# A change to a kernel

A Trainium2 kernel in raw Bass. Each change is traced through the code before it is run; then its result is given, and at the end why.

## The inputs

From the reference program:

~~~python
kernel_name = 'mk_cond_seq_d2_seqx_r4_13ce27'
~~~

The reference program's inputs, by name, type and shape:

~~~text
x: float32 [16, 256, 256]
cond_1024: float32 [16, 256]
mask_BxSxSx11_ik0: int32 [16, 256, 256, 11]
L0_cond_W_self: float32 [256, 512]
L0_cond_b_self: float32 [256]
L0_cond_w_bias: float32 [11]
L0_cond_b_bias: float32 []
L0_cond_Wq: float32 [2, 256, 256]
L0_cond_bq: float32 [2, 256]
L0_cond_Wk: float32 [2, 256, 256]
L0_cond_bk: float32 [2, 256]
L0_cond_Wout: float32 [2, 16, 16, 256]
L0_cond_bout: float32 [2, 256]
L1_cond_mat_qkv_w: float32 [768, 256]
L1_cond_q_bias: float32 [256]
L1_cond_v_bias: float32 [256]
L1_cond_scale_mul: float32 [1, 16, 1, 1]
L1_cond_proj_w: float32 [256, 256]
L1_cond_proj_b: float32 [256]
L1_cond_ada_w: float32 [1536, 256]
L1_cond_ada_b: float32 [1536]
L1_cond_fc1_w: float32 [1024, 256]
L1_cond_fc1_b: float32 [1024]
L1_cond_fc2_w: float32 [256, 1024]
L1_cond_fc2_b: float32 [256]
~~~

## The kernel

This version passes the check below. Parts that the changes do not touch are left out, as marked.

~~~python
from contextlib import ExitStack
import concourse.bass as bass
from concourse import mybir
from concourse.alu_op_type import AluOpType as ALU
F32 = mybir.dt.float32
BF16 = mybir.dt.bfloat16
I32 = mybir.dt.int32
ACT = mybir.ActivationFunctionType
AX_X = mybir.AxisListType.X
P = 128
B, N, F = 16, 256, 256
T = N // P
C2 = F // P
H, HD = 16, 16
HT = P // HD
# ... lines 16 to 20 left out
NORM_EPS2 = 1e-24
MAX_SCALE_MUL = 4.605170185988092
SEED = 1597463007.0
SLOT = 16
NSLOT = 6
KROWS = NSLOT * SLOT
Q_PARTS = (0, 0, 0, 1, 1, 2)
K_PARTS = (0, 1, 2, 0, 1, 0)
def ge(eng, sem, value):
    if not isinstance(value, int) or value > 0:
        eng.wait_ge(sem, value)
# ... lines 32 to 45 left out
def build(nc, t):
    with ExitStack() as top:
        def alloc(scope, name, shape, dt=F32):
            return scope.enter_context(nc.sbuf_tensor(name, shape, dt))
        def sems(scope, *names):
            return [scope.enter_context(nc.semaphore(n)) for n in names]
        ps = top.enter_context(nc.psum_tensor("ps", [P, 8, 512], F32))
# ... lines 53 to 64 left out
        ada = alloc(top, "ada", [P, 6 * C2, B])
        bias_qk = alloc(top, "bias_qk", [P, 2 * F])
        b_v = alloc(top, "b_v", [P, C2])
        b_proj = alloc(top, "b_proj", [P, C2])
        b_fc1 = alloc(top, "b_fc1", [P, DFF // P])
        b_fc2 = alloc(top, "b_fc2", [P, C2])
        head_scale = alloc(top, "head_scale", [P, H])
        late_weights, = sems(top, "late_weights")
        LATE = 9 * 16
        with ExitStack() as graph:
# ... lines 75 to 85 left out
            with ExitStack() as setup:
# ... lines 87 to 101 left out
                (consts_set, first_in, ada_in, kv_in, small_in, exp_made, sig_made, silu_made, cond_mm,
                 cond_out, sum20_mm, nz_made, cond20_made, feat20_mm, feat20_made, kv_mm, kv_out,
                 ada_mm, ada_out, chain) = sems(
# ... lines 105 to 124 left out
                def _(pool):
# ... lines 126 to 134 left out
                    nc.gpsimd.affine_select(out=head_of_row[:], in_=head_of_row[:], compare_op=ALU.is_ge, fill=0.0,
                                            base=0, pattern=[[-HD, HT]], channel_multiplier=1).then_inc(chain, 1)
                    pool.wait_ge(chain, 3)
                    nc.gpsimd.affine_select(out=head_of_row[:], in_=head_of_row[:], compare_op=ALU.is_ge, fill=0.0,
                                            base=HD - 1, pattern=[[HD, HT]], channel_multiplier=-1).then_inc(consts_set, 1)
# ... lines 140 to 142 left out
                def _(act):
# ... lines 144 to 152 left out
                    nc.scalar.activation(exp_neg[:], condT[:], ACT.Exp, scale=-1.0).then_inc(exp_made, 1)
                    for dst, src in ((w_qkv, t["w_qkvT"]), (w_proj, t["w_projT"]), (w_fc1, t["w_fc1T"]),
                                     (w_fc2, t["w_fc2T"])):
                        act.dma_start(dst[:], src.rearrange("(k p) n -> p k n", p=P)).then_inc(late_weights, 16)
                    for dst, src in ((b_v, t["b_v"]), (b_proj, t["b_proj"]), (b_fc1, t["b_fc1"]), (b_fc2, t["b_fc2"])):
                        act.dma_start(dst[:], src).then_inc(late_weights, 16)
                    act.wait_ge(small_in, 9 * 16)
                    act.wait_ge(chain, 4)
                    nc.scalar.activation(head_scale[:], scale_in[:], ACT.Exp).then_inc(exp_made, 1)
                    for c in range(2 * C2):
                        act.wait_ge(kv_mm, 2 * c + 1)
                        nc.scalar.activation(k_all[:, c, :], ps[:, 4, 0:B * M], ACT.Identity,
                                             bias=b_k[:, c // C2, c % C2:c % C2 + 1]).then_inc(kv_out, 1)
                        act.wait_ge(kv_mm, 2 * c + 2)
                        nc.scalar.activation(v_all[:, c, :], ps[:, 5, 0:B * M], ACT.Copy).then_inc(kv_out, 1)
                @block.vector
                def _(dve):
                    nc.vector.memset(bias_qk[:, F:2 * F], 0.0).then_inc(late_weights, 16)
# ... lines 171 to 173 left out
                    nc.vector.tensor_scalar(b_q[:], b_q[:], float(HD) ** -0.5, None, ALU.mult).then_inc(chain, 1)
                    nc.vector.tensor_tensor(b_out_sum[:], b_out[:, 0, :], b_out[:, 1, :], ALU.add).then_inc(chain, 1)
                    dve.wait_ge(exp_made, 1)
                    nc.vector.tensor_scalar(sig[:], exp_neg[:], 1.0, None, ALU.add).then_inc(sig_made, 1)
# ... lines 178 to 180 left out
                    nc.vector.tensor_tensor(silu[:], condT[:], sig[:], ALU.mult).then_inc(silu_made, 1)
                    dve.wait_ge(cond_mm, 1)
                    nc.vector.tensor_copy(q_cond[:], ps[:, 0, 0:C2 * B].rearrange("p (k b) -> p k b", b=B)).then_inc(cond_out, 1)
                    dve.wait_ge(sum20_mm, 1)
                    nc.vector.tensor_scalar(nz20[:], ps[:, 1, 0:B * M], 0.0, None, ALU.not_equal).then_inc(nz_made, 1)
                    dve.wait_ge(nz_made, 1)
                    dve.wait_ge(cond_out, 1)
                    for k in range(C2):
                        nc.vector.tensor_tensor(cond20[:, k, :].rearrange("p (b m) -> p b m", m=M),
                                                nz20[:].rearrange("p (b m) -> p b m", m=M),
                                                q_cond[:, k, :].unsqueeze(2).broadcast_to([P, B, M]), ALU.mult).then_inc(cond20_made, 1)
                    dve.wait_ge(cond20_made, C2)
                    dve.wait_ge(feat20_mm, 1)
                    for k in range(C2):
                        nc.vector.scalar_tensor_tensor(out=feat20[:, k, :], in0=ps[:, 2 + k, 0:B * M], scalar=b_self[:, k:k + 1],
                                                       in1=cond20[:, k, :], op0=ALU.add, op1=ALU.add).then_inc(feat20_made, 1)
                    dve.wait_ge(ada_mm, 1)
                    for j in range(6 * C2):
                        scaled = 2 * C2 <= j < 4 * C2
                        nc.vector.tensor_scalar(ada[:, j, :], ps[:, 6, j * B:(j + 1) * B], b_ada[:, j:j + 1],
                                                1.0 if scaled else 0.0, ALU.add, ALU.add).then_inc(ada_out, 1)
# ... lines 202 to 235 left out
            graph_block(nc, graph, t, alloc, sems, ps, dict(
                x_res=x_res, ident=ident, ones=ones, head_of_row=head_of_row, w_x=w_x, w_q=w_q, b_self=b_self, b_q=b_q,
                b_out_sum=b_out_sum, w_label=w_label, b_label=b_label, q_cond=q_cond, k_all=k_all, v_all=v_all))
        with ExitStack() as attention:
            attention_block(nc, attention, t, alloc, sems, ps, dict(
                x_res=x_res, ident=ident, ident_b=ident_b, neg_half=neg_half, ln_eps=ln_eps, zero=zero, w_qkv=w_qkv, w_proj=w_proj, ada=ada,
                bias_qk=bias_qk, b_v=b_v, b_proj=b_proj, head_scale=head_scale, late_weights=late_weights, LATE=LATE))
        with ExitStack() as ffn:
            ffn_block(nc, ffn, t, alloc, sems, ps, dict(
                x_res=x_res, ident=ident, neg_half=neg_half, ln_eps=ln_eps, zero=zero, w_fc1=w_fc1, w_fc2=w_fc2, ada=ada, b_fc1=b_fc1, b_fc2=b_fc2))
def halves(ps, bank):
    return ps[:, bank, :].rearrange("p (a n) -> p a n", a=2)
def graph_block(nc, scope, t, alloc, sems, ps, g):
# ... lines 249 to 252 left out
    xT = alloc(scope, "xT", [P, 2, C2, N])
    x_in = alloc(scope, "x_in", [P, 2, T, F])
    adj = alloc(scope, "adj", [P, 2, E2 * L], I32)
    weighted = alloc(scope, "weighted", [P, E2 * L])
    count = alloc(scope, "count", [P, E2])
# ... lines 258 to 260 left out
    nz = alloc(scope, "nz", [P, N])
    cond = alloc(scope, "cond", [P, C2, N])
    qT = alloc(scope, "qT", [P, 2, 2, C2, N])
    k_blocks = alloc(scope, "k_blocks", [P, 2, 2 * C2, HT, M])
    v_masked = alloc(scope, "v_masked", [P, 2 * C2, HT, M])
    v_blocks = alloc(scope, "v_blocks", [G4, 2, H // 2, 64])
    scores = alloc(scope, "scores", [P, 2, 2, T, H, M])
    row_max = alloc(scope, "row_max", [P, 2, T, H])
    total = alloc(scope, "row_sum", [P, 2, T, H])
    inverse = alloc(scope, "row_inverse", [P, 2, T, H])
    weightT = alloc(scope, "weightT", [G4, 2, T, 4, P])
    outT = alloc(scope, "outT", [P, C2, N])
    xT_in, x_arrived, adj_in = (sems(scope, f"{n}_even", f"{n}_odd") for n in ("xT_in", "x_in_arrived", "adj_in"))
    (sums_mm, nz_made, cond_made, feat_mm, feat_out, q_mm, q_out, kb_made, vm_made, vt_mm,
     vb_made, cnt_made, lab_w, lab_made, neg_made, edge_made, aff_mm, aff_out, max_made, shifted, exp_made,
     sum_made, rec_made, norm_made, wT_mm, wT_out, pv_mm, outT_made, out_mm, x_made) = sems(
        scope, "sums_mm", "nz_made_g", "cond_made", "feat_mm", "feat_out", "q_mm", "q_out",
        "kb_made", "vm_made", "vt_mm", "vb_made", "cnt_made", "lab_w", "lab_made", "neg_made", "edge_made",
        "aff_mm", "aff_out", "max_made", "shifted", "exp_made_g", "sum_made", "rec_made", "norm_made", "wT_mm", "wT_out",
        "pv_mm", "outT_made", "out_mm", "x_made")
    block = scope.enter_context(nc.Block())
    def feat_at(b):
        return x_res[:, bass.ds(b * T, T), :]
    @block.sync
    def _(sp):
        def turn(f, b, c, par):
            if f is not None:
                ge(sp, feat_mm, f - 1)
                sp.dma_start(xT[:, par], t["xT"][:, bass.ds(f * N, N)].rearrange("(k p) n -> p k n", p=P)).then_inc(xT_in[par], 16)
                ge(sp, lab_w, f - 1)
                ge(sp, cnt_made, f - 1)
                sp.dma_start(adj[:, par].rearrange("p (t e) -> p t e", t=T),
                             t["adj"][bass.ds(f * N, N), :].rearrange("(t p) e -> p t e", p=P)).then_inc(adj_in[par], 16)
            if b is not None:
                ge(sp, x_made, b - 1)
                sp.dma_start(x_in[:, 1 - par], t["x"][bass.ds(b * N, N), :].rearrange("(t p) f -> p t f", p=P)
# ... lines 297 to 299 left out
    def _(pool):
        own = head_of_row[:].unsqueeze(2).broadcast_to([P, HT, M])
        def shift(b, par, d):
            pool.wait_ge(max_made, 2 * b + d + 1)
            nc.gpsimd.tensor_tensor(scores[:, par, d], scores[:, par, d], row_max[:, d].unsqueeze(3).broadcast_to([P, T, H, M]),
                                    ALU.subtract).then_inc(shifted, 1)
        def normalise(b, par, d):
            pool.wait_ge(rec_made, 2 * b + d + 1)
            nc.gpsimd.tensor_tensor(scores[:, par, d], scores[:, par, d], inverse[:, d].unsqueeze(3).broadcast_to([P, T, H, M]),
                                    ALU.mult).then_inc(norm_made, 1)
        def turn(f, b, c, par):
            if b is not None:
                ge(pool, vt_mm, 2 * b)
                for k in range(2 * C2):
                    nc.gpsimd.tensor_tensor(v_masked[:, k], v_all[:, k, bass.ds(b * M, M)].unsqueeze(1).broadcast_to([P, HT, M]),
                                            own, ALU.mult).then_inc(vm_made, 1)
                shift(b, 1 - par, 0)
            if f is not None:
                ge(pool, aff_mm, 2 * (f - 1))
                for k in range(2 * C2):
                    nc.gpsimd.tensor_tensor(k_blocks[:, par, k], k_all[:, k, bass.ds(f * M, M)].unsqueeze(1).broadcast_to([P, HT, M]),
                                            own, ALU.mult).then_inc(kb_made, 1)
# ... lines 322 to 327 left out
    def _(act):
# ... lines 329 to 331 left out
        def take_queries(f, par, d):
            act.wait_ge(q_mm, 2 * f + d + 1)
            for k in range(C2):
                nc.scalar.activation(qT[:, par, d, k, :], halves(ps, 2 + d)[:, k, :], ACT.Identity,
                                     bias=b_q[:, d, k:k + 1], scale=float(HD) ** -0.5).then_inc(q_out, 1)
        def take_weights(c, d):
            act.wait_ge(wT_mm, 2 * c + d + 1)
            ge(act, pv_mm, c)
            nc.scalar.activation(weightT[:, d], ps[0:G4, 6:8, :].rearrange("p t (c n) -> p t c n", c=4),
                                 ACT.Copy).then_inc(wT_out, 1)
        def turn(f, b, c, par):
            if f is not None:
                act.wait_ge(nz_made, f + 1)
                ge(act, feat_out, f)
                for k in range(C2):
                    nc.scalar.activation(cond[:, k, :], nz[:], ACT.Identity, bias=b_self[:, k:k + 1],
                                         scale=q_cond[:, k, bass.ds(f, 1)]).then_inc(cond_made, 1)
# ... lines 349 to 353 left out
            if b is not None:
# ... lines 355 to 357 left out
                nc.scalar.activation(v_blocks[:, 1 - par], ps[0:G4, 0, :].rearrange("p (c v) -> p c v", v=64),
                                     ACT.Copy).then_inc(vb_made, 1)
# ... lines 360 to 365 left out
    def _(dve):
        def raw_scores(b, par, d):
# ... lines 368 to 370 left out
            for tt in range(T):
                nc.vector.tensor_tensor(
                    scores[:, par, d, tt], ps[:, 4 + tt, 0:H * M].rearrange("p (h m) -> p h m", m=M),
                    edge_bias[:, par, tt, d, :].unsqueeze(1).broadcast_to([P, H, M]), ALU.add).then_inc(aff_out, 1)
            dve.wait_ge(aff_out, T * (2 * b + d + 1))
            nc.vector.tensor_reduce(row_max[:, d], scores[:, par, d], AX_X, ALU.max).then_inc(max_made, 1)
        def nonzero(f):
            dve.wait_ge(sums_mm, f + 1)
            ge(dve, cond_made, C2 * f)
            nc.vector.tensor_scalar(nz[:], halves(ps, 4)[:, 0, :], 0.0, None, ALU.not_equal).then_inc(nz_made, 1)
        def features(f):
            dve.wait_ge(feat_mm, f + 1)
            dve.wait_ge(cond_made, C2 * (f + 1))
            nc.vector.tensor_tensor(feat_at(f), halves(ps, 1), cond[:], ALU.add).then_inc(feat_out, 1)
        def label_products(f, par):
            dve.wait_ge(adj_in[par], loads(f, par))
            edges = adj[:, par].rearrange("p (e l) -> p e l", l=L)
            nc.vector.tensor_reduce(count[:], edges, AX_X, ALU.add).then_inc(cnt_made, 1)
            nc.vector.tensor_tensor(weighted[:].rearrange("p (e l) -> p e l", l=L), edges,
                                    w_label[:].unsqueeze(1).broadcast_to([P, E2, L]), ALU.mult).then_inc(lab_w, 1)
        def label_sums(f, par):
            dve.wait_ge(cnt_made, f + 1)
            nc.vector.tensor_scalar(no_edge[:], count[:], 0.0, NEG, ALU.is_le, ALU.mult).then_inc(neg_made, 1)
            dve.wait_ge(lab_w, f + 1)
            nc.vector.tensor_reduce(label_bias[:], weighted[:].rearrange("p (e l) -> p e l", l=L), AX_X,
                                    ALU.add).then_inc(lab_made, 1)
        def edge_biases(f, par):
            dve.wait_ge(neg_made, f + 1)
            dve.wait_ge(lab_made, f + 1)
            nc.vector.scalar_tensor_tensor(out=edge_bias[:, par].rearrange("p t d m -> p (t d m)"), in0=label_bias[:],
                                           scalar=b_label[:, 0:1], in1=no_edge[:], op0=ALU.add, op1=ALU.add).then_inc(edge_made, 1)
        def sums(b, par, d):
            dve.wait_ge(exp_made, 2 * b + d + 1)
            nc.vector.tensor_reduce(total[:, d], scores[:, par, d], AX_X, ALU.add).then_inc(sum_made, 1)
            dve.wait_ge(sum_made, 2 * b + d + 1)
            nc.vector.reciprocal(inverse[:, d], total[:, d]).then_inc(rec_made, 1)
        def take_output(c):
            dve.wait_ge(pv_mm, c + 1)
            ge(dve, out_mm, c)
            for k in range(C2):
                nc.vector.scalar_tensor_tensor(out=outT[:, k, :], in0=halves(ps, 1)[:, k, :], scalar=b_out_sum[:, k:k + 1],
                                               in1=feat_at(c)[:, k, :], op0=ALU.add, op1=ALU.add).then_inc(outT_made, 1)
        def residual(c, par):
# ... lines 414 to 416 left out
            nc.vector.scalar_tensor_tensor(
                out=x_res[:, bass.ds(c * T, T), :].rearrange("p t f -> p (t f)"), in0=ps[:, 0, :], scalar=0.0,
                in1=x_in[:, par].rearrange("p t f -> p (t f)"), op0=ALU.max, op1=ALU.add).then_inc(x_made, 1)
# ... lines 420 to 443 left out
    def _(pe):
        def raw_scores(b, par, d):
# ... lines 446 to 448 left out
            if d == 0:
                pe.wait_ge(nz_made, B if following(b) is None else b + 2)
# ... lines 451 to 454 left out
            for tt in range(T):
                for k in range(C2):
                    mm = nc.tensor.matmul(ps[:, 4 + tt, k * HT * M:(k + 1) * HT * M], qT[:, par, d, k, tt * P:(tt + 1) * P],
                                          k_blocks[:, par, C2 * d + k].rearrange("p h m -> p (h m)"), start=True, stop=True)
            mm.then_inc(aff_mm, 1)
        def row_sums(f, par):
            pe.wait_ge(xT_in[par], loads(f, par))
            ge(pe, aff_out, 2 * T * (f - 1))
            for k in range(C2):
                mm = nc.tensor.matmul(halves(ps, 4)[:, 0, :], ones[:], xT[:, par, k, :], start=(k == 0), stop=(k == C2 - 1))
            mm.then_inc(sums_mm, 1)
        def features(f, par):
            ge(pe, outT_made, C2 * (f - 2))
            for m in range(C2):
                for k in range(C2):
                    mm = nc.tensor.matmul(halves(ps, 1)[:, m, :], w_x[:, k, m * P:(m + 1) * P], xT[:, par, k, :],
                                          start=(k == 0), stop=(k == C2 - 1))
            mm.then_inc(feat_mm, 1)
        def queries(f, d):
            pe.wait_ge(feat_out, f + 1)
            ge(pe, q_out, 2 * C2 * f)
            for m in range(C2):
                for k in range(C2):
                    mm = nc.tensor.matmul(halves(ps, 2 + d)[:, m, :], w_q[:, d, k, m * P:(m + 1) * P], feat_at(f)[:, k, :],
# ... lines 479 to 495 left out
        def output_channels(c, par, fronts):
# ... lines 497 to 499 left out
            for m in range(C2):
                for d in range(2):
                    for j in range(2):
                        mm = nc.tensor.matmul(halves(ps, 1)[64 * j:64 * j + 64, m, :], v_blocks[:, par, 2 * (C2 * d + m) + j, :],
# ... lines 504 to 513 left out
        def turn(f, b, c, par):
# ... lines 515 to 529 left out
            if c is not None:
                output_channels(c, par, B if f is None else f + 1)
            if f is not None:
                queries(f, 1)
            if c is not None:
                output_tokens(c, B if b is None else b + 1)
        turns(turn, pe, 3)
def norm_stats(nc, x_res, b, stats, stats_made):
    for tt in range(T):
        nc.vector.bn_stats(stats[:, tt, :], x_res[:, bass.ds(b * T + tt, 1), :].rearrange("p a f -> p (a f)")).then_inc(stats_made, 1)
def norm_moments(nc, stats, mean_var, mv_made):
    for tt in range(T):
        nc.vector.bn_aggr(mean_var[:, tt, :], stats[:, tt, :]).then_inc(mv_made, 1)
def norm_root(pool, nc, b, mean_var, g, var_eps, rstd, mv_made, eps_made, rstd_made):
    pool.wait_ge(mv_made, T * (b + 1))
    nc.gpsimd.tensor_tensor(var_eps[:], mean_var[:, :, 1], g["ln_eps"][:], ALU.add).then_inc(eps_made, 1)
    pool.wait_ge(eps_made, b + 1)
    nc.gpsimd.tensor_tensor(rstd[:], var_eps[:], g["neg_half"][:], ALU.pow).then_inc(rstd_made, 1)
def attention_block(nc, scope, t, alloc, sems, ps, g):
    x_res, ident, ident_b = g["x_res"], g["ident"], g["ident_b"]
    w_qkv, w_proj, ada, bias_qk = g["w_qkv"], g["w_proj"], g["ada"], g["bias_qk"]
    b_v, b_proj, head_scale = g["b_v"], g["b_proj"], g["head_scale"]
    HH = T * 2 * H
    parts_dram = nc.dram_tensor("parts_dram", (2, HT, 3, HD, C2 * N), BF16, kind="Internal").ap()
    stats = alloc(scope, "stats", [P, T, 6])
    mean_var = alloc(scope, "mean_var", [P, T, 2])
# ... lines 556 to 558 left out
    x1T = alloc(scope, "x1T", [P, 2, C2, N])
    qk = alloc(scope, "qk", [P, T, 2 * F])
    squares = alloc(scope, "squares", [P, T, 2 * F])
    sum_sq = alloc(scope, "sum_sq", [P, HH])
    minus_half = alloc(scope, "minus_half", [P, HH])
    root = [alloc(scope, f"root{i}", [P, HH]) for i in range(2)]
    root_sq = alloc(scope, "root_sq", [P, HH])
    root_err = alloc(scope, "root_err", [P, HH])
    qkn = alloc(scope, "qkn", [P, T, 2 * F])
    parts = alloc(scope, "parts", [P, 2, 3, C2 * N], BF16)
    rest = alloc(scope, "rest", [P, 2, C2 * N])
    q_stack = alloc(scope, "q_stack", [KROWS + 1, 2, H, N], BF16)
    k_stack = alloc(scope, "k_stack", [KROWS + 1, 2, H, N], BF16)
    v_ones = alloc(scope, "v_ones", [P, 2, T, H, 2 * HD])
    neg_max = alloc(scope, "neg_max", [P, T, H], BF16)
    neg_maxT = alloc(scope, "neg_maxT", [HT, 2, N], BF16)
    probsT = alloc(scope, "probsT", [P, 4, 1024])
    o_sumsT = alloc(scope, "o_sumsT", [P, 2, 2 * N])
    denom = alloc(scope, "denom", [P, T, H])
# ... lines 578 to 595 stand in the diff
            if f is None:
                return
            ge(sp, stack_in, f * (9 * 16))
            for part, made in enumerate((high_made, mid_made, low_made)):
                for w in range(2):
                    sp.wait_ge(made, 2 * f + w + 1)
                    sp.dma_start(parts_dram[w, :, part], parts[:, w, part]).then_inc(parts_out, 16)
            sp.wait_ge(parts_out, 6 * 16 * (f + 1))
            ge(sp, st_mm, f * 8 - 8)
# ... lines 605 to 608 left out
            for slot, part in enumerate(Q_PARTS):
                sp.dma_start(rows(q_stack, slot, 1), whole(0, part, 1)).then_inc(stack_in, 16)
            for slot, n in ((0, 3), (3, 2), (5, 1)):
                sp.dma_start(rows(k_stack, slot, n), whole(1, 0, n)).then_inc(stack_in, 16)
        turns(turn, sp, 4)
    @block.gpsimd
    def _(pool):
        nc.gpsimd.memset(v_ones[:], 1.0).then_inc(consts, 1)
        pool.wait_ge(consts, 1)
        nc.gpsimd.memset(k_stack[KROWS:KROWS + 1], 1.0).then_inc(consts, 1)
        pool.wait_ge(consts, 2)
        norm_root(pool, nc, 0, mean_var, g, var_eps, rstd, mv_made, eps_made, rstd_made)
        def turn(f, b, c, d, par):
            ahead = following(f)
            if ahead is not None:
                norm_root(pool, nc, ahead, mean_var, g, var_eps, rstd, mv_made, eps_made, rstd_made)
# ... lines 625 to 630 left out
    def _(act):
        def shift_scale(n, par):
            act.wait_ge(xt_mm, n + 1)
            ge(act, v_mm, n - 1)
            for k in range(C2):
                nc.scalar.activation(x1T[:, par, k, :], halves(ps, 1)[:, k, :], ACT.Identity,
                                     bias=ada[:, 4 * C2 + k, bass.ds(n, 1)],
                                     scale=ada[:, 2 * C2 + k, bass.ds(n, 1)]).then_inc(x1_out, 1)
        def square(f, tt):
            act.wait_ge(qk_out, T * f + tt + 1)
            ge(act, ss_made, f)
            nc.scalar.activation(squares[:, tt, :], qk[:, tt, :], ACT.Square).then_inc(sq_made, 1)
        def take_v(b, par):
            act.wait_ge(v_mm, b + 1)
            ge(act, pv_mm, 4 * (b - 1))
            if isinstance(b, int):
                ge(act, consts, 2)
            nc.scalar.activation(v_ones[:, par, :, :, 0:HD], halves(ps, 0).rearrange("p t (h d) -> p t h d", d=HD),
                                 ACT.Copy).then_inc(v_out, 1)
# ... lines 650 to 656 stand in the diff
            act.wait_ge(st_mm, 8 * c + s + 1)
            ge(act, pv_mm, 4 * c + s // 2 - 1)
            nc.scalar.activation(probsT[:, s % 4, :], ps[:, 6:8, :].rearrange("p a n -> p (a n)"),
                                 ACT.Exp).then_inc(exp_made, 1)
# ... lines 661 to 672 stand in the diff
                    square(f, 1)
                if c is not None and s < 8:
                    probabilities(c, s)
                if f is not None and s == 1:
                    square(f, 0)
                if b is not None and s == 2:
                    take_v(b, 1 - par)
                if f is not None and s == 4:
                    ge(act, parts_out, 6 * 16 * f)
                    for w in range(2):
                        act.wait_ge(qkt_mm, 2 * f + w + 1)
                        nc.scalar.activation(parts[:, w, 0, :], ps[:, w, :], ACT.Copy).then_inc(high_made, 1)
                if f is not None and s == 5:
# ... lines 686 to 697 stand in the diff
                take_sums(c, 1)
            if b is not None:
                take_maxima(b, 1 - par, 1)
        shift_scale(0, 0)
        turns(turn, act, 4)
    @block.vector
    def _(dve):
        def normalise(n):
            dve.wait_ge(rstd_made, n + 1)
            ge(dve, xt_mm, n)
            for tt in range(T):
                nc.vector.tensor_scalar(x_hat[:, tt, :], x_res[:, bass.ds(n * T + tt, 1), :].rearrange("p a f -> p (a f)"),
                                        mean_var[:, tt, 0:1], rstd[:, tt:tt + 1], ALU.subtract, ALU.mult).then_inc(xhat_made, 1)
        def take_qk(f, tt):
# ... lines 712 to 752 stand in the diff
                dve.wait_ge(high_made, 2 * f + w + 1)
                ge(dve, low_made, 2 * f)
                nc.vector.tensor_tensor(rest[:, w, :], ps[:, w, :], parts[:, w, 0, :], ALU.subtract).then_inc(rest_made, 1)
        def divide(d):
            dve.wait_ge(otok_mm, d + 1)
            places = ps[:, 0:2, :].rearrange("p t (g d) -> p t g d", d=2 * HD)
            nc.vector.reciprocal(denom[:], places[:, :, :, HD]).then_inc(den_made, 1)
            dve.wait_ge(den_made, d + 1)
            ge(dve, ot_mm, d)
            for tt in range(T):
                nc.vector.tensor_tensor(o_tok[:, tt, :].rearrange("p (c h d) -> p h c d", c=C2, d=HD),
# ... lines 764 to 775 stand in the diff
            nc.vector.tensor_tensor(x, ps[:, 0, :], x, ALU.add).then_inc(res_made, 1)
        norm_stats(nc, x_res, 0, stats, stats_made)
# ... lines 778 to 808 stand in the diff
    @block.tensor
    def _(pe):
        pe.wait_ge(g["late_weights"], g["LATE"])
        def norm_transposed(n, d):
            pe.wait_ge(xhat_made, T * (n + 1))
            if d is not None:
                pe.wait_ge(proj_out, C2 * (d + 1))
            else:
                ge(pe, rest_made, 2 * n)
            for tt in range(T):
                for k in range(C2):
                    mm = nc.tensor.transpose(halves(ps, 1)[:, k, tt * P:(tt + 1) * P], x_hat[:, tt, k * P:(k + 1) * P], ident[:])
            mm.then_inc(xt_mm, 1)
        def make_qk(f, par, tt):
            pe.wait_ge(x1_out, C2 * (f + 1))
            if tt == 0:
                ge(pe, res_made, f - 3)
                if isinstance(f, int):
# ... lines 827 to 829 left out
                                      start=(k == 0), stop=(k == C2 - 1))
            mm.then_inc(qk_mm, 1)
        def make_v(b, par, f):
            if f is not None:
                pe.wait_ge(qk_out, T * f + 1)
            else:
                ge(pe, res_made, b - 2)
            for tt in range(T):
                for k in range(C2):
# ... lines 839 to 861 stand in the diff
            pe.wait_ge(qkn_made, f + 1)
            ge(pe, v_out, f)
            for w in range(2):
                for tt in range(T):
                    for k in range(C2):
                        mm = nc.tensor.transpose(halves(ps, w)[:, k, tt * P:(tt + 1) * P],
                                                 qkn[:, tt, w * F + k * P:w * F + (k + 1) * P], ident[:])
                mm.then_inc(qkt_mm, 1)
        def col_scores(c, par, s):
            if s % 4 == 0:
                pe.wait_ge(m_row_in[s // 4], 16 * (c + 1))
            ge(pe, exp_made, 8 * c + s)
            for j in range(2):
                place = 2 * s + j
                for kt in range(T):
# ... lines 877 to 894 stand in the diff
            mm.then_inc(pv_mm, 1)
        def output_tokens(d, f):
            pe.wait_ge(os_out, 2 * (d + 1))
            if f is not None:
                pe.wait_ge(rest_made, 2 * (f + 1))
            else:
                pe.wait_ge(v_out, B)
                ge(pe, res_made, d)
                ge(pe, proj_out, C2 * d)
            for tt in range(T):
                for hg in range(4):
                    o = (hg % 2) * N + tt * P
                    mm = nc.tensor.transpose(ps[:, tt, hg * P:(hg + 1) * P], o_sumsT[:, hg // 2, o:o + P], ident[:])
            mm.then_inc(otok_mm, 1)
        def output_channels(d):
            pe.wait_ge(otok_made, T * (d + 1))
            for tt in range(T):
                for k in range(C2):
                    mm = nc.tensor.transpose(halves(ps, 0)[:, k, tt * P:(tt + 1) * P], o_tok[:, tt, k * P:(k + 1) * P], ident[:])
            mm.then_inc(ot_mm, 1)
        def project(d):
            pe.wait_ge(ot_out, C2 * (d + 1))
            for m in range(C2):
                for k in range(C2):
                    mm = nc.tensor.matmul(halves(ps, 1)[:, m, :], w_proj[:, k, m * P:(m + 1) * P], oT[:, k, :],
                                          start=(k == 0), stop=(k == C2 - 1))
            mm.then_inc(proj_mm, 1)
        def residual(d):
            pe.wait_ge(proj_out, C2 * (d + 1))
            for tt in range(T):
                for k in range(C2):
                    mm = nc.tensor.transpose(ps[:, 0, (C2 * tt + k) * P:(C2 * tt + k + 1) * P], projT[:, k, tt * P:(tt + 1) * P],
                                             ident[:])
            mm.then_inc(res_mm, 1)
        def turn(f, b, c, d, par):
# ... lines 930 to 951 stand in the diff
                    residual(d)
                if following(f) is not None and s == 9:
                    norm_transposed(following(f), d)
            if b is not None:
                max_transposed(b, 1)
        norm_transposed(0, None)
        turns(turn, pe, 4)
def ffn_block(nc, scope, t, alloc, sems, ps, g):
    x_res, ident, ada = g["x_res"], g["ident"], g["ada"]
    w_fc1, w_fc2, b_fc1, b_fc2 = g["w_fc1"], g["w_fc2"], g["b_fc1"], g["b_fc2"]
    DT = DFF // P
    stats = alloc(scope, "stats_f", [P, T, 6])
    mean_var = alloc(scope, "mean_var_f", [P, T, 2])
# ... lines 965 to 967 left out
    x2T = alloc(scope, "x2T", [P, C2, N])
    hidden = alloc(scope, "hidden", [P, 2, DT, N])
    outT = alloc(scope, "outT_f", [P, C2, N])
    result = alloc(scope, "result", [P, 2, T * F])
    (stats_made, mv_made, eps_made, rstd_made, xhat_made, xt_mm, x2_out, fc1_mm, gelu_made, fc2_mm, outT_made, out_mm,
     result_made) = sems(
        scope, "stats_made_f", "mv_made_f", "eps_made_f", "rstd_made_f", "xhat_made_f", "xt_mm_f", "x2_out", "fc1_mm",
        "gelu_made", "fc2_mm", "outT_made_f", "out_mm_f", "result_made")
    stored = sems(scope, "stored_even", "stored_odd")
    block = scope.enter_context(nc.Block())
    @block.sync
    def _(sp):
        def turn(f, b, c, par):
            if c is not None:
                sp.wait_ge(result_made, c + 1)
                sp.dma_start(t["out"][bass.ds(c * N, N), :].rearrange("(t p) f -> p t f", p=P),
                             result[:, par, :].rearrange("p (t f) -> p t f", t=T)).then_inc(stored[par], 16)
        turns(turn, sp, 3)
        for par in range(2):
            sp.wait_ge(stored[par], 16 * (B // 2))
    @block.gpsimd
    def _(pool):
        norm_root(pool, nc, 0, mean_var, g, var_eps, rstd, mv_made, eps_made, rstd_made)
        def turn(f, b, c, par):
            if following(f) is not None:
                norm_root(pool, nc, following(f), mean_var, g, var_eps, rstd, mv_made, eps_made, rstd_made)
        turns(turn, pool, 3)
    @block.scalar
    def _(act):
        def shift_scale(n):
            act.wait_ge(xt_mm, n + 1)
            ge(act, fc1_mm, DT // 2 * n)
            for k in range(C2):
                nc.scalar.activation(x2T[:, k, :], halves(ps, 0)[:, k, :], ACT.Identity, bias=ada[:, 5 * C2 + k, bass.ds(n, 1)],
                                     scale=ada[:, 3 * C2 + k, bass.ds(n, 1)]).then_inc(x2_out, 1)
        def turn(f, b, c, par):
# ... lines 1004 to 1006 left out
            for m in range(DT):
# ... lines 1008 to 1011 left out
                nc.scalar.activation(hidden[:, par, m, :], halves(ps, 1 + m // 2)[:, m % 2, :], ACT.Gelu,
                                     bias=b_fc1[:, m:m + 1]).then_inc(gelu_made, 1)
# ... lines 1014 to 1016 left out
    def _(dve):
        def normalise(n):
            dve.wait_ge(rstd_made, n + 1)
            ge(dve, xt_mm, n)
            for tt in range(T):
                nc.vector.tensor_scalar(x_hat[:, tt, :], x_res[:, bass.ds(n * T + tt, 1), :].rearrange("p a f -> p (a f)"),
                                        mean_var[:, tt, 0:1], rstd[:, tt:tt + 1], ALU.subtract, ALU.mult).then_inc(xhat_made, 1)
        def turn(f, b, c, par):
            ahead = following(f)
            if ahead is not None:
                norm_stats(nc, x_res, ahead, stats, stats_made)
                dve.wait_ge(stats_made, T * (f + 2))
            if c is not None:
                dve.wait_ge(fc2_mm, c + 1)
                ge(dve, out_mm, c)
                for k in range(C2):
                    nc.vector.tensor_scalar(outT[:, k, :], halves(ps, 5)[:, k, :], b_fc2[:, k:k + 1],
                                            ada[:, C2 + k, bass.ds(c, 1)], ALU.add, ALU.mult).then_inc(outT_made, 1)
            if ahead is not None:
                norm_moments(nc, stats, mean_var, mv_made)
            if c is not None:
                dve.wait_ge(out_mm, c + 1)
                ge(dve, stored[par], loads(c, par) - 16)
                nc.vector.tensor_tensor(result[:, par, :], ps[:, 6, :],
                                        x_res[:, bass.ds(c * T, T), :].rearrange("p t f -> p (t f)"), ALU.add).then_inc(result_made, 1)
            if ahead is not None:
                normalise(ahead)
        norm_stats(nc, x_res, 0, stats, stats_made)
        dve.wait_ge(stats_made, T)
        norm_moments(nc, stats, mean_var, mv_made)
# ... lines 1047 to 1049 left out
    def _(pe):
        def norm_transposed(n):
            pe.wait_ge(xhat_made, T * (n + 1))
            ge(pe, x2_out, C2 * n)
            for tt in range(T):
                for k in range(C2):
                    mm = nc.tensor.transpose(halves(ps, 0)[:, k, tt * P:(tt + 1) * P], x_hat[:, tt, k * P:(k + 1) * P], ident[:])
            mm.then_inc(xt_mm, 1)
        def hidden_of(f, m):
# ... lines 1059 to 1062 left out
            for k in range(C2):
                mm = nc.tensor.matmul(halves(ps, 1 + m // 2)[:, m % 2, :], w_fc1[:, k, m * P:(m + 1) * P], x2T[:, k, :],
# ... lines 1065 to 1067 left out
        def output(b, par):
            pe.wait_ge(gelu_made, DT * (b + 1))
            ge(pe, outT_made, C2 * b)
            for k in range(C2):
                for m in range(DT):
                    mm = nc.tensor.matmul(halves(ps, 5)[:, k, :], w_fc2[:, m, k * P:(k + 1) * P], hidden[:, par, m, :],
# ... lines 1074 to 1095 left out
def kernel(x, cond_1024, mask_BxSxSx11_ik0, L0_cond_W_self, L0_cond_b_self, L0_cond_w_bias, L0_cond_b_bias, L0_cond_Wq,
# ... lines 1097 to 1105 left out
    flat = np.asarray(x).reshape(B * N, F)
    mask = np.asarray(mask_BxSxSx11_ik0)
    adj = np.stack([mask[:, :, :M, :], np.swapaxes(mask[:, :M, :, :], 1, 2)], axis=2)
    arrays = {
        "x": flat, "xT": flat.T, "adj": adj.reshape(B * N, 2 * M * L), "condT": np.asarray(cond_1024).T,
# ... lines 1111 to 1115 left out
        "scale_mul": np.asarray(L1_cond_scale_mul).reshape(H), "w_projT": np.asarray(L1_cond_proj_w).T,
        "b_proj": columns(L1_cond_proj_b), "w_adaT": np.asarray(L1_cond_ada_w).T, "b_ada": columns(L1_cond_ada_b),
# ... lines 1118 to 1126 left out
    tensors["out"] = nc.dram_tensor("out_x", (B * N, F), F32, kind="ExternalOutput").ap()
    build(nc, tensors)
    ran = run_bass_kernel_spmd(nc, [sent], core_ids=[0])
    return ran.results[0]["out_x"].reshape(B, N, F)
~~~

## The check

Each version is built for the chip and then run in the instruction-level simulator with its race detector on. The run must end, and the outputs must be finite and agree with the reference within bounds. A version can fail by a data race, a semaphore race, a deadlock, NaN or inf, wrong values, a read of memory that it has not written, or a refusal by the build. The simulator fills memory that was never written with NaN and refuses most reads of bytes that still belong to an earlier tile.

## Change 1, to the kernel above

~~~diff
--- before.py
+++ after.py
@@ -578,18 +578,27 @@
     o_tok = alloc(scope, "o_tok", [P, T, F])
     oT = alloc(scope, "oT", [P, C2, N])
     projT = alloc(scope, "projT", [P, C2, N])
+    b_gated = alloc(scope, "b_gated", [P, C2, B])
     (stats_made, mv_made, eps_made, rstd_made, xhat_made, xt_mm, x1_out, qk_mm, qk_out, v_mm, v_out, sq_made, ss_made,
      root_step, qkn_made, qkt_mm, high_made, rest_made, mid_made, low_made, parts_out, stack_in, s_mm, max_made, m_mm, m_out,
      m_low_in, m_high_in, st_mm, exp_made, pv_mm, os_out, otok_mm, den_made, otok_made, ot_mm, ot_out, proj_mm, proj_out,
-     res_mm, res_made, consts) = sems(
+     res_mm, res_made, consts, gated_bias) = sems(
         scope, "stats_made", "mv_made", "eps_made", "rstd_made", "xhat_made", "xt_mm", "x1_out", "qk_mm", "qk_out", "v_mm",
         "v_out", "sq_made", "ss_made", "root_step", "qkn_made", "qkt_mm", "high_made", "rest_made", "mid_made", "low_made",
         "parts_out", "stack_in", "s_mm", "max_made_a", "m_mm", "m_out", "m_low_in", "m_high_in", "st_mm", "exp_made_a",
         "pv_mm_a", "os_out", "otok_mm", "den_made", "otok_made", "ot_mm", "ot_out", "proj_mm", "proj_out", "res_mm",
-        "res_made", "consts")
+        "res_made", "consts", "gated_bias")
     m_row_in = (m_low_in, m_high_in)
     block = scope.enter_context(nc.Block())
     SLOTS = 10
+    ROW_GROUPS = 16
+    FIRST = (0, 0, 1, 2, 4, 6, 8, 10, 12, 14, 16)
+    def groups(s):
+        return range(FIRST[s], FIRST[s + 1])
+    def group_bank(n):
+        return 3 + (n if n < 10 else n + 1) % 3
+    def maxima_bank(i):
+        return 3 + (10, 17)[i] % 3
     @block.sync
     def _(sp):
         def turn(f, b, c, d, par):
@@ -650,7 +659,7 @@
         def take_maxima(b, par, i):
             act.wait_ge(m_mm, 2 * b + i + 1)
             ge(act, m_row_in[i], 16 * b)
-            nc.scalar.activation(neg_maxT[:, i, :], ps[0:HT, 3 + i, 0:N // 2].bitcast(BF16), ACT.Copy).then_inc(m_out, 1)
+            nc.scalar.activation(neg_maxT[:, i, :], ps[0:HT, maxima_bank(i), 0:N // 2].bitcast(BF16), ACT.Copy).then_inc(m_out, 1)
             act.wait_ge(m_out, 2 * b + i + 1)
             act.dma_start(q_stack[KROWS:KROWS + 1, par, HT * i:HT * (i + 1)], neg_maxT[:, i, :]).then_inc(m_row_in[i], 16)
         def probabilities(c, s):
@@ -661,12 +670,20 @@
         def take_sums(c, i):
             act.wait_ge(pv_mm, 4 * c + 2 * i + 2)
             ge(act, otok_mm, c)
-            nc.scalar.activation(o_sumsT[:, i, :], ps[:, 2 + i, :], ACT.Copy).then_inc(os_out, 1)
+            nc.scalar.activation(o_sumsT[:, i, :], ps[:, 2, :], ACT.Copy).then_inc(os_out, 1)
         def add_bias_v(d):
             act.wait_ge(ot_mm, d + 1)
             ge(act, proj_mm, d)
             for k in range(C2):
                 nc.scalar.activation(oT[:, k, :], halves(ps, 0)[:, k, :], ACT.Identity, bias=b_v[:, k:k + 1]).then_inc(ot_out, 1)
+        def gate(d):
+            act.wait_ge(proj_mm, d + 1)
+            ge(act, res_mm, d)
+            if isinstance(d, int):
+                ge(act, gated_bias, C2)
+            for k in range(C2):
+                nc.scalar.activation(projT[:, k, :], halves(ps, 1)[:, k, :], ACT.Identity, bias=b_gated[:, k, bass.ds(d, 1)],
+                                     scale=ada[:, k, bass.ds(d, 1)]).then_inc(proj_out, 1)
         def turn(f, b, c, d, par):
             for s in range(SLOTS):
                 if f is not None and s == 2:
@@ -686,12 +703,14 @@
                     for w in range(2):
                         act.wait_ge(rest_made, 2 * f + w + 1)
                         nc.scalar.activation(parts[:, w, 1, :], rest[:, w, :], ACT.Copy).then_inc(mid_made, 1)
-                if b is not None and s == 6:
+                if b is not None and s == 7:
                     take_maxima(b, 1 - par, 0)
                 if d is not None and s == 7:
                     add_bias_v(d)
-                if c is not None and s == 7:
+                if c is not None and s == 6:
                     take_sums(c, 0)
+                if d is not None and s == 8:
+                    gate(d)
             if following(f) is not None:
                 shift_scale(following(f), 1 - par)
             if c is not None:
@@ -712,41 +731,40 @@
             dve.wait_ge(qk_mm, T * f + tt + 1)
             ge(dve, sq_made, T * f)
             nc.vector.tensor_tensor(qk[:, tt, :], ps[:, tt, :], bias_qk[:], ALU.add).then_inc(qk_out, 1)
-        def unit_qk(f):
+        STEPS = 14
+        def link(f, n, ins):
+            ins.then_inc(root_step, 1)
+            dve.wait_ge(root_step, f * STEPS + n)
+        def sum_squares(f):
             dve.wait_ge(sq_made, T * (f + 1))
             nc.vector.tensor_reduce(sum_sq[:], squares[:].rearrange("p t (h d) -> p (t h) d", d=HD), AX_X,
                                     ALU.add).then_inc(ss_made, 1)
-            count = [0]
-            STEPS = 14
-            def link(ins):
-                count[0] += 1
-                ins.then_inc(root_step, 1)
-                dve.wait_ge(root_step, f * STEPS + count[0])
+        def first_guess(f):
             dve.wait_ge(ss_made, f + 1)
-            link(nc.vector.tensor_scalar(sum_sq[:], sum_sq[:], NORM_EPS2, None, ALU.max))
+            link(f, 1, nc.vector.tensor_scalar(sum_sq[:], sum_sq[:], NORM_EPS2, None, ALU.max))
             nc.vector.tensor_scalar(minus_half[:], sum_sq[:], -0.5, None, ALU.mult).then_inc(root_step, 1)
-            count[0] += 1
-            link(nc.vector.tensor_scalar(root[0][:].bitcast(I32), sum_sq[:].bitcast(I32), 1, None, ALU.arith_shift_right))
-            link(nc.vector.tensor_scalar(root[1][:].bitcast(I32), root[0][:].bitcast(I32), -1.0, SEED, ALU.mult, ALU.add))
-            for n in range(3):
-                old, new = root[(n + 1) % 2], root[n % 2]
-                link(nc.vector.tensor_tensor(root_sq[:], old[:], old[:], ALU.mult))
-                link(nc.vector.tensor_tensor(root_err[:], root_sq[:], minus_half[:], ALU.mult))
-                link(nc.vector.scalar_tensor_tensor(out=new[:], in0=root_err[:], scalar=1.5, in1=old[:], op0=ALU.add, op1=ALU.mult))
+            link(f, 3, nc.vector.tensor_scalar(root[0][:].bitcast(I32), sum_sq[:].bitcast(I32), 1, None, ALU.arith_shift_right))
+            link(f, 4, nc.vector.tensor_scalar(root[1][:].bitcast(I32), root[0][:].bitcast(I32), -1.0, SEED, ALU.mult, ALU.add))
+        def newton(f, n):
+            old, new = root[(n + 1) % 2], root[n % 2]
+            link(f, 3 * n + 5, nc.vector.tensor_tensor(root_sq[:], old[:], old[:], ALU.mult))
+            link(f, 3 * n + 6, nc.vector.tensor_tensor(root_err[:], root_sq[:], minus_half[:], ALU.mult))
+            link(f, 3 * n + 7, nc.vector.scalar_tensor_tensor(out=new[:], in0=root_err[:], scalar=1.5, in1=old[:],
+                                                              op0=ALU.add, op1=ALU.mult))
+        def unit_qk(f):
             norm = root[0]
             by = norm[:].rearrange("p (t w h) -> p t w h", t=T, w=2)
-            link(nc.vector.tensor_tensor(by[:, :, 0, :], by[:, :, 0, :], head_scale[:].unsqueeze(1).broadcast_to([P, T, H]), ALU.mult))
-            assert count[0] == STEPS
+            link(f, STEPS, nc.vector.tensor_tensor(by[:, :, 0, :], by[:, :, 0, :], head_scale[:].unsqueeze(1).broadcast_to([P, T, H]),
+                                                   ALU.mult))
             ge(dve, qkt_mm, 2 * f)
             nc.vector.tensor_tensor(qkn[:].rearrange("p t (h d) -> p (t h) d", d=HD), qk[:].rearrange("p t (h d) -> p (t h) d", d=HD),
                                     norm[:].unsqueeze(2).broadcast_to([P, HH, HD]), ALU.mult).then_inc(qkn_made, 1)
-        def maxima(b, s):
-            if s == 0:
+        def maxima(b, n):
+            if n == 0:
                 ge(dve, m_mm, 2 * b)
-            dve.wait_ge(s_mm, 8 * b + s + 1)
-            hg, tt = s // 2, s % 2
-            nc.vector.tensor_reduce(neg_max[:, tt, 4 * hg:4 * hg + 4],
-                                    ps[:, 4:6, :].rearrange("p a (h n) -> p (a h) n", h=2), AX_X, ALU.max,
+            dve.wait_ge(s_mm, ROW_GROUPS * b + n + 1)
+            pair, tt = n // 2, n % 2
+            nc.vector.tensor_reduce(neg_max[:, tt, 2 * pair:2 * pair + 2], halves(ps, group_bank(n)), AX_X, ALU.max,
                                     negate=True).then_inc(max_made, 1)
         def rests(f):
             for w in range(2):
@@ -764,12 +782,6 @@
                                         places[:, tt, :, 0:HD].rearrange("p (h c) d -> p h c d", c=C2),
                                         denom[:, tt, :].rearrange("p (h c) -> p h c", c=C2).unsqueeze(3).broadcast_to([P, HT, C2, HD]),
                                         ALU.mult).then_inc(otok_made, 1)
-        def gate(d):
-            dve.wait_ge(proj_mm, d + 1)
-            ge(dve, res_mm, d)
-            for k in range(C2):
-                nc.vector.tensor_scalar(projT[:, k, :], halves(ps, 1)[:, k, :], b_proj[:, k:k + 1], ada[:, k, bass.ds(d, 1)],
-                                        ALU.add, ALU.mult).then_inc(proj_out, 1)
         def residual(d):
             dve.wait_ge(res_mm, d + 1)
             x = x_res[:, bass.ds(d * T, T), :].rearrange("p t f -> p (t f)")
@@ -778,31 +790,38 @@
         dve.wait_ge(stats_made, T)
         norm_moments(nc, stats, mean_var, mv_made)
         normalise(0)
+        for k in range(C2):
+            nc.vector.tensor_scalar(b_gated[:, k, :], ada[:, k, :], b_proj[:, k:k + 1], None, ALU.mult).then_inc(gated_bias, 1)
         def turn(f, b, c, d, par):
             ahead = following(f)
             for s in range(SLOTS):
-                if b is not None and s >= 2 and s != 5:
-                    maxima(b, s - 2)
                 if f is not None and s < 2:
                     take_qk(f, s)
                 if ahead is not None and s == 1:
                     norm_stats(nc, x_res, ahead, stats, stats_made)
-                if f is not None and s == 2:
-                    if ahead is not None:
-                        dve.wait_ge(stats_made, T * (f + 2))
-                    unit_qk(f)
-                    if ahead is not None:
-                        norm_moments(nc, stats, mean_var, mv_made)
+                    dve.wait_ge(stats_made, T * (f + 2))
                 if f is not None and s == 5:
                     rests(f)
-                if b is not None and s == 5:
-                    maxima(b, s - 2)
+                for n in (groups(s) if b is not None else ()):
+                    maxima(b, n)
+                    if f is not None and n == 2:
+                        newton(f, 0)
+                        newton(f, 1)
+                if ahead is not None and s == 3:
+                    norm_moments(nc, stats, mean_var, mv_made)
+                if f is not None and s == 2:
+                    sum_squares(f)
+                    first_guess(f)
+                if f is not None and s == 3:
+                    if b is None:
+                        newton(f, 0)
+                        newton(f, 1)
+                    newton(f, 2)
+                    unit_qk(f)
                 if d is not None and s == 6:
                     divide(d)
                 if ahead is not None and s == 7:
                     normalise(ahead)
-                if d is not None and s == 8:
-                    gate(d)
             if d is not None:
                 residual(d)
         turns(turn, dve, 4)
@@ -839,23 +858,25 @@
                     mm = nc.tensor.matmul(halves(ps, 0)[:, tt, :], x1T[:, par, k, tt * P:(tt + 1) * P], w_qkv[:, k, 2 * F:3 * F],
                                           start=(k == 0), stop=(k == C2 - 1))
             mm.then_inc(v_mm, 1)
-        def row_scores(b, par, s):
-            if s == 0:
+        def row_scores(b, par, n):
+            if n == 0:
                 pe.wait_ge(stack_in, 9 * 16 * (b + 1))
+            if n == 12:
+                pe.wait_ge(m_out, 2 * b + 1)
+            elif n == 2:
                 ge(pe, m_out, 2 * b)
-            ge(pe, max_made, 8 * b + s)
-            hg, tt = s // 2, s % 2
-            for j in range(4):
-                mm = nc.tensor.matmul(ps[:, 4 + j // 2, (j % 2) * N:(j % 2 + 1) * N],
-                                      q_stack[0:KROWS, par, 4 * hg + j, tt * P:(tt + 1) * P], k_stack[0:KROWS, par, 4 * hg + j, :],
+            else:
+                ge(pe, max_made, ROW_GROUPS * b + n - (2 if n < 3 else 1 if 10 <= n <= 11 else 2))
+            pair, tt = n // 2, n % 2
+            for j in range(2):
+                mm = nc.tensor.matmul(halves(ps, group_bank(n))[:, j, :],
+                                      q_stack[0:KROWS, par, 2 * pair + j, tt * P:(tt + 1) * P], k_stack[0:KROWS, par, 2 * pair + j, :],
                                       start=True, stop=True)
             mm.then_inc(s_mm, 1)
         def max_transposed(b, i):
-            pe.wait_ge(max_made, 8 * b + 4 * (i + 1))
-            if i == 0:
-                ge(pe, os_out, 2 * (b - 1))
-            for tt in range(T):
-                mm = nc.tensor.transpose(ps[0:HT, 3 + i, tt * P // 2:(tt + 1) * P // 2].bitcast(BF16),
+            pe.wait_ge(max_made, ROW_GROUPS * b + 8 * (i + 1))
+            for tt in range(T):
+                mm = nc.tensor.transpose(ps[0:HT, maxima_bank(i), tt * P // 2:(tt + 1) * P // 2].bitcast(BF16),
                                          neg_max[:, tt, HT * i:HT * (i + 1)], ident_b[:])
             mm.then_inc(m_mm, 1)
         def split_qk(f):
@@ -877,18 +898,14 @@
                     mm = nc.tensor.matmul(ps[:, 6 + j, kt * N:(kt + 1) * N], k_stack[:, par, place, kt * P:(kt + 1) * P],
                                           q_stack[:, par, place, :], start=True, stop=True)
             mm.then_inc(st_mm, 1)
-        def values(c, par, hg, b):
-            if hg == 0:
-                ge(pe, os_out, 2 * c - 1)
-            if hg == 2:
-                ge(pe, os_out, 2 * c)
-                if b is not None:
-                    pe.wait_ge(m_out, 2 * b + 1)
+        def values(c, par, hg):
+            if hg % 2 == 0:
+                ge(pe, os_out, 2 * c + hg // 2)
             pe.wait_ge(exp_made, 8 * c + 2 * hg + 2)
             for kt in range(T):
                 for j in range(4):
                     place = 4 * hg + j
-                    mm = nc.tensor.matmul(halves(ps, 2 + hg // 2)[32 * j:32 * j + 32, hg % 2, :],
+                    mm = nc.tensor.matmul(halves(ps, 2)[32 * j:32 * j + 32, hg % 2, :],
                                           v_ones[:, par, kt, HT * (place % 2) + place // 2, :],
                                           probsT[:, (2 * hg + j // 2) % 4, (j % 2) * 2 * N + kt * N:(j % 2) * 2 * N + (kt + 1) * N],
                                           start=(kt == 0), stop=(kt == T - 1))
@@ -930,22 +947,22 @@
             for s in range(SLOTS):
                 if c is not None and s < 8:
                     col_scores(c, par, s)
-                if b is not None and s >= 2:
-                    row_scores(b, 1 - par, s - 2)
+                for n in (groups(s) if b is not None else ()):
+                    if n == 10:
+                        max_transposed(b, 0)
+                    row_scores(b, 1 - par, n)
                 if f is not None and s < 2:
                     make_qk(f, par, s)
                 if b is not None and s == 2:
                     make_v(b, 1 - par, f)
                 if f is not None and s == 4:
                     split_qk(f)
-                if b is not None and s == 6:
-                    max_transposed(b, 0)
                 if d is not None and s == 6:
                     output_tokens(d, f)
                 if d is not None and s == 7:
                     output_channels(d)
                 if c is not None and s % 2 == 1 and s > 1:
-                    values(c, par, s // 2 - 1, b)
+                    values(c, par, s // 2 - 1)
                 if d is not None and s == 8:
                     project(d)
                 if d is not None and s == 9:
~~~

### Trace

1. The hunks, in order.
- New SBUF tile `b_gated` [128, 2, 16], semaphore `gated_bias`, helpers `groups`, `group_bank`, `maxima_bank`.
- `take_maxima` reads `maxima_bank(i)`.
- `take_sums` reads bank 2 for both i. New ScalarE `gate` reads bank 1, writes `projT`.
- ScalarE slots: `take_sums(c, 0)` at s=6, `take_maxima(.., 0)` at s=7, `gate` at s=8.
- `unit_qk` is split, with explicit `root_step` counts. `maxima` handles 16 groups, one bank each.
- VectorE `gate` is removed.
- VectorE writes `b_gated` and gets a new slot order.
- `row_scores` and `max_transposed` get new waits on `m_out` and `max_made`.
- `values` writes bank 2 only.
- TensorE turn: groups per slot, `max_transposed(b, 0)` before n=10.

2. Bank rotation. `group_bank` for n=0..9 is 3,4,5,3,4,5,3,4,5,3. For n=10..15 it uses n+1 = 11..16 and gives 5,3,4,5,3,4. `maxima_bank(0)` = 3+10%3 = 4 and `maxima_bank(1)` = 3+17%3 = 5. `FIRST` gives s1:{0}, s2:{1}, s3:{2,3}, up to s9:{14,15}, sixteen in all. Bank 3 is free of `values` now, and banks 6 and 7 belong to `col_scores`.

3. Is each bank read out before it is rewritten? `maxima(b, n)` raises `max_made` to 16b+n+1.
- n=0, bank 3: last user is group 14 of b-1, count 16b-1. The wait is 16b-2, one short. But `max_transposed(b-1, 1)` earlier on TensorE waited for 16(b-1)+16 = 16b, which covers it.
- n=1, bank 4: group 15 of b-1, count 16b, met by the same earlier wait.
- n=2, bank 5: holds transposed maxima 1 of b-1. `ge(pe, m_out, 2 * b)` is the copy out.
- n=3..9: last user n-3, count 16b+n-2, equal to the wait.
- `max_transposed(b, 0)`, bank 4: last user group 7, count 16b+8, equal to `8 * (i + 1)`. It reads heads 0..7, groups 0..7.
- n=10, bank 5: group 8, count 16b+9, wait n-1 = 9. n=11, bank 3: group 9, count 10, wait 10.
- n=12, bank 4: `m_out` ≥ 2b+1.
- n=13, bank 5: group 10, count 11, wait 11. n=14: group 11, 12. n=15: group 12, 13.
- `max_transposed(b, 1)`, bank 5: wait 16b+16 covers group 13.
At b=0 the waits of -2, -1 and 0 are skipped by `ge` and the banks are free across the block boundary. At b=15 the last wait is 256, the total of increments. `neg_max` is rewritten only after `ge(dve, m_mm, 2 * b)`.

4. Bank 2. `values(c, hg)` runs at s=3,5,7,9 for hg=0..3. hg=0 waits `os_out` ≥ 2c, the copy `take_sums(c-1, 1)`. hg=2 waits 2c+1, the copy `take_sums(c, 0)`, which waits `pv_mm` ≥ 4c+2 (hg=1, s=5). `take_sums(c, 1)` waits 4c+4. Each j writes its own quadrant; hg=1's `start` clears bits after hg=0's group has ended, so the data stands. The dropped `os_out` wait in `max_transposed` and the `m_out` wait in `values` guarded bank 3, no longer shared.

5. `o_sumsT` against `output_tokens`. `take_sums(c, 0)` at s=6 waits `otok_mm` ≥ c; with d = c-1, that is `output_tokens(d)` at TensorE s=6. Does TensorE reach it? At s=6 it first runs `col_scores(c, 6)` (needs `exp_made` 8c+6, ScalarE s=5), groups 8 and 9 (`max_made` 6, 7, VectorE s≤5), then `output_tokens`, needing `rest_made` from VectorE s=5. None needs ScalarE beyond s=5, so no cycle.

6. Cycles in the middle slots.
- TensorE s=3: n=3 needs `max_made` 1 (VectorE s=1). VectorE s=1 runs `take_qk(f, 1)` before `maxima(b, 0)`; it needs `make_qk(f, 1)`, TensorE s=1, after `row_scores` 0, which needs only `stack_in`.
- VectorE s=2: `maxima(1)`, then `sum_squares` needs `sq_made` from ScalarE s=2, which needs `qk_out` from s=1.
- TensorE s=4: groups 4, 5 need counts 2, 3 (VectorE s=2, s=3); `split_qk` needs `qkn_made` from VectorE s=3, which needs `maxima(3)` from TensorE s=3.
- VectorE s=4 needs groups 4, 5, issued before `split_qk`. VectorE s=5 `rests` needs `high_made` (ScalarE s=4, after `split_qk`). TensorE s=5 groups 6, 7 need counts 4, 5 from VectorE s≤4.
- TensorE s=7: `max_transposed` needs count 8 (VectorE s=5); ScalarE s=7 runs `probabilities(c, 7)`, then `take_maxima`, both fed by the head of TensorE s=7. n=12 at s=8 follows. `values` hg=2 needs ScalarE s=6.
- s=8: `project` needs `add_bias_v` (s=7); `gate` follows; `residual(d)` at s=9 waits `proj_out`.
Every wait points to an earlier slot or an earlier line.

7. Newton chain. Increments of `root_step`: 1 (max), 2 (`minus_half`, unlinked), 3, 4, then 5..7, 8..10, 11..13, and 14. The wait for 3 covers increment 2 before `root_err` reads `minus_half`. With b set: newton 0 and 1 after `maxima(2)` at s=3, then newton 2 and `unit_qk`. With b None the branch at s=3 runs all three. `first_guess` at s=2 precedes both. newton(2) writes `root[0]`, the `norm` read. `root[0]` of the next turn is rewritten after `link(f, 1)`; the `qkn` multiply that reads it is ordered by `qkn_made` → `split_qk` → `high_made` → the wait in `rests`.

8. `stats` and `mean_var`. `norm_moments` at s=3 follows the `stats_made` wait at s=1. It overwrites `mean_var` read by `normalise(f)`; that chain is `xhat_made` → `xt_mm` → `x1_out` → `qk_mm`, waited in `take_qk`. Next `norm_stats` follows `rstd_made`, which follows `mv_made`.

9. The gate. Identity(ps·ada + b_proj·ada) equals (ps + b_proj)·ada up to rounding. `b_gated` is written by VectorE before the turns. Does VectorE have `b_proj` landed? It is loaded by `act.dma_start(...).then_inc(late_weights, 16)` and, in the printed lines, only TensorE waits: `pe.wait_ge(g["late_weights"], g["LATE"])`. The old VectorE `gate` was ordered through `proj_mm`. The new read sits after `normalise(0)`, whose waits are `rstd_made` 1 and `ge(dve, xt_mm, 0)`, skipped; `rstd_made` comes from GpSimd through `mv_made` from VectorE itself. No path passes TensorE in this block. `graph_block` receives no `late_weights`. A block end orders engines, but the Trainium skill, "DMA: Bandwidth & Descriptors", states that only the full completion count shows a DMA's data landed, and no engine has waited for it before this read. Lines 171–173 sit beside the `bias_qk` memset, and are left out; `LATE` = 9·16 counts that memset and eight DMAs, and is handed only to this block. So the DMA write of `b_proj` and the VectorE read are unordered on the printed lines.

10. Remaining on the gate: ScalarE reads `b_gated` after `ge(act, gated_bias, C2)` on the integer first trip. `projT` is guarded by `res_mm`; bank 1 reuse by `proj_out`. Bias and scale as [128, 1] fp32 pointers match `shift_scale`'s form. `ada` was written in the setup block.

11. Weighing. Banks, counts and slot order all close, and no deadlock appears. The one open access is the read of `b_proj` in the `b_gated` loop, with no wait on `late_weights` ahead of it. The data will have landed long before in time, so values stay right, but the missing order holds on every schedule, and the race detector is expected to report it at the start of the attention block.

Verdict before the run: it fails with a data race (chance of passing: 35 in 100).

### Result

The version failed with a data race.

~~~text
RaceCondition: Single-core race (core 0)
READ(b_proj) without proper synchronization with prior op WRITE(b_proj) that updates late_weights to 112, but this READ only waited on late_weights >= 0. The prior op is SDMA packets on HWDGE queue of Activation (qActDynamicHW) engines 0,1,2,3,4,5,6,7,8,9,10,11,12,13,14,15 (#14 on engine 0).
Prior Instruction I-98 : ACT DMACopy out=[dt.float32@b_proj_set:[[2, 128], [1, 2]]] in=[dt.float32@in_b_proj_set:[[2, 128], [1, 2]]] queue=qActDynamicHW mode=Copy oob_is_err=True cce_op=AluOpType.bypass single_packet=False ant_dge_precooked=True  update:S[late_weights]+=16
Current Instruction I-3156 : DVE TensorScalarPtr out=[dt.float32@b_gated_set:[[32, 128], [1, 16]]] in=[dt.float32@ada_set:[[192, 128], [1, 16]], dt.float32@b_proj_set:[[2, 128], [1, 1]]] op0=AluOpType.mult reverse0=False op1=AluOpType.bypass reverse1=False apply_transpose=False is_tensor_scalar_addr=False is_scalar_tensor_tensor=False is_tensor_tensor_scan=False negate_second_output=False  update:S[gated_bias]++1
~~~

## Trying a fix

Step 9 found it: ACT's DMA write of `b_proj`, the one taking `late_weights` to 112, is unordered with DVE's `b_gated` read, which waited for 0. One VectorE wait for the full `LATE`, 144, supplies the order; 112 could include other DMAs' partial increments.

~~~diff
--- before.py
+++ after.py
@@ -791,4 +791,5 @@
         norm_moments(nc, stats, mean_var, mv_made)
         normalise(0)
+        dve.wait_ge(g["late_weights"], g["LATE"])
         for k in range(C2):
             nc.vector.tensor_scalar(b_gated[:, k, :], ada[:, k, :], b_proj[:, k:k + 1], None, ALU.mult).then_inc(gated_bias, 1)
~~~

The eight DMAs and the `bias_qk` memset raise `late_weights` to exactly 144, all issued in the setup block, so the wait covers the write and cannot form a cycle with this block. TensorE already makes the same wait. The remaining risk is a second fault behind the first, in the new bank rotation or in `gate`, whose `gated_bias` wait stands only on integer trips; there `otok_made` through `proj_mm` still orders it after VectorE's earlier writes. Chance of passing: 86 in 100.

The patched version passed the check.

The run confirms that the wait for `LATE` closes the race and that no second fault lay behind it in this check; the patched version was not run on a chip. The patch cures the fault and keeps the whole change. It holds VectorE's `b_gated` loop and first turn for all nine increments, though `take_qk` already follows TensorE's same wait through `qk_mm`. By the printed waits, the loop could also stand after the first `take_qk` (not run).

## Why change 1 failed

In the kernel before the change the VectorE `gate` read `b_proj` behind `dve.wait_ge(proj_mm, d + 1)`, and TensorE had first run `pe.wait_ge(g["late_weights"], g["LATE"])`. That chain was the protection. The rule is in the Trainium skill, "DMA: Bandwidth & Descriptors": only the full completion count shows that data has landed.

On a chip the order is missing too, but the whole of `graph_block` lies between the DMA's issue and the read, so a stale read is unlikely (not run).

The trace in hindsight. Step 9 decided it: it named the DMA, the new VectorE read, the lost order through `proj_mm` and the absent wait. One clause of step 6 is false: `row_scores` 0 does not need only `stack_in`, since it also waits for `max_made` at 16b-2, as step 3 counts. That count is already met, so no cycle follows, and the patched version passed with the line as it stood. Step 9 rested partly on left-out lines beside the `bias_qk` memset; the message's "late_weights >= 0" settles that VectorE has no such wait there, and that the block boundaries gave no order to the DMA. Step 11's claim that values stay right without the wait is not run, since the race stopped the version.

To carry over. When a change moves the read of a DMA-loaded tile to another engine or an earlier point, list the waits that the old read inherited through other engines and check that the new reader waits for the full count of the DMA's semaphore, directly or through a chain.
